# A change to a kernel

A Trainium2 kernel in raw Bass for eight cores. Each change is traced through the code before it is run; then its result is given, and at the end why.

## The inputs

From the reference program:

~~~python
kernel_name = 'mk_sandwich_d1_jaxref_1024_8fa582'
~~~

The reference program's inputs, by name, type and shape, before any split over the cores:

~~~text
L0_attn_x: float32 [8, 4096, 1024]
L0_ffn_slot_init: float32 [64, 1024]
L0_ffn_w1: float32 [2048, 512]
L0_ffn_b1: float32 [512]
L0_ffn_w2: float32 [512, 64]
L0_ffn_b2: float32 [64]
L0_ffn_tau: float32 [1]
L0_ffn_Wih: float32 [3072, 1024]
L0_ffn_Whh: float32 [3072, 1024]
L0_ffn_bih: float32 [3072]
L0_ffn_bhh: float32 [3072]
L0_ffn_wq: float32 [1024, 256]
L0_ffn_bq: float32 [256]
L0_ffn_wk: float32 [1024, 256]
L0_ffn_bk: float32 [256]
L0_ffn_wv: float32 [1024, 1024]
L0_ffn_bv: float32 [1024]
L0_ffn_ln_g: float32 [1024]
L0_ffn_ln_b: float32 [1024]
L0_ffn_wvp: float32 [1024, 1024]
L0_ffn_bvp: float32 [1024]
L0_ffn_wo: float32 [1024, 1024]
L0_ffn_bo: float32 [1024]
~~~

## The kernel

This version passes the check below. Parts that the changes do not touch are left out, as marked.

~~~python
import numpy as np
import ml_dtypes
import concourse.bass as bass
import concourse.mybir as mybir
from concourse.bass_utils import run_bass_kernel_spmd
from contextlib import ExitStack
F32 = mybir.dt.float32
BF16 = mybir.dt.bfloat16
AF = mybir.ActivationFunctionType
OP = mybir.AluOpType
AX = mybir.AxisListType.X
P = 128
NT = 32
NP = NT // 2
D = 1024
H = 512
NS = 64
DQ = 256
EPS = 1e-5
ROOT_EPS = EPS ** 0.5
NCORES = 8
NX1 = 5
GROUPS = (0, 1, 2, 3, 4, 6, 8, 10, 12, 16, 20, 24, 28, NT)
NX3 = 8
GC = 4
NW = 3
NSP = 4
NMID = 3
NCHUNK = 52
NG = NCHUNK // GC
ROWS = ("bhr", "bhz", "bhn", "bir", "biz", "bin", "bv", "g", "b", "bo")
NROW = 2 * len(ROWS) + 1
SELECT = {"r": ("bhr", "bir"), "z": ("bhz", "biz"), "hn": ("bhn",), "in": ("bin",), "bv": ("bv",),
          "g": ("g",), "b": ("b",), "bo0": 0, "bo1": 1, "b2": 2}
NSEL = len(SELECT)
def _build():
    nc = bass.Bass("TRN2", target_bir_lowering=False, dynamic_dma_scratch_size=4096)
    def din(name, shp, dt=F32):
        return nc.dram_tensor(name, shp, dt, kind="ExternalInput").ap()
    x_d = din("x", [NP, P, 2 * D])
    out_d = nc.dram_tensor("out", [NT * P, D], F32, kind="ExternalOutput").ap()
    w1a_d = din("w1a", [2, P, 2 * D])
    w1b_d = din("w1b", [2, P, 2 * D])
    w2_d = din("w2", [P, 4 * NS])
    b1_d = din("b1", [P, 4])
    tau_d = din("tau", [1])
    st_d = din("slotT", [P, 8 * NS])
    spk_d = din("slotP", [P, H])
    whh_d = din("whh", [3, 2, 2, P, 2 * D])
    wmid_d = din("wmid", [NG, 2, P, 2 * D])
    x2_d = nc.dram_tensor("x2", [NSP, P, 2 * D], F32, kind="Internal").ap()
    rows_d = din("rows", [NROW, H])
    bqk_d = din("bqk", [P, 12])
    cmat_d = din("c_mat", [P, 4 * P], BF16)
    ce2_d = din("c_e2", [P, NT])
    cps_d = din("c_ps", [P, P])
    csel_d = din("c_sel", [NS, NSEL * P], BF16)
    out_r = out_d.rearrange("(j p) c -> p j c", p=P)
    def row(ap, n, parts):
        return ap.rearrange("(o j) -> o j", o=1).broadcast_to((parts, n))
    es = ExitStack()
    with es:
        sbt = lambda name, shp, dt=F32: es.enter_context(nc.sbuf_tensor(name, shp, dt))
        sem = lambda name: es.enter_context(nc.semaphore(name))
        sb_x = sbt("sb_x", [P, NT * D])
        cmat = sbt("cmat", [P, 4 * P], BF16)
        c_e2 = sbt("ce2", [P, NT])
        alpha = sbt("alpha", [P, NT * NS], BF16)
        gh = sbt("gh", [P, 3 * H])
        sT = sbt("sT", [P, 8 * NS], BF16)
        w2 = sbt("w2_s", [P, 4 * NS], BF16)
        mv = sbt("mv", [P, NT * 2])
        nm = sbt("nm", [P, NT])
        r1 = sbt("r1", [P, NT])
        sq = sbt("sqs", [P, NT])
        s2 = sq
        vr = sbt("vr", [P, NT])
        r3 = vr
        half = sbt("half", [P, 4])
        nb = sbt("nb", [P, NT])
        tmp = sbt("tmp", [P, 8])
        smT = sbt("smT", [P, 8], BF16)
        smf = sbt("smf", [P, 8])
        b1c = sbt("b1c", [P, 4])
        hbias = sbt("hbias", [P, 4])
        brow = sbt("brow", [NS, H], BF16)
        csel = sbt("csel", [NS, NSEL * P], BF16)
        tau = sbt("tau_s", [P, 1])
        itau = sbt("itau", [P, 1])
        dnr = mv[:, 0:1]
        bn6 = sbt("bn6", [P, 24])
        bqk = sbt("bqk_s", [P, 12])
        wsl = sbt("wsl", [P, NW * GC * D], BF16)
        x1b = sbt("x1b", [P, NX1 * D], BF16)
        tri, upr, one, eye = (cmat[:, k * P:(k + 1) * P] for k in range(4))
        R0 = es.enter_context(nc.psum_tensor("R0", [P, D], F32))
        R1 = es.enter_context(nc.psum_tensor("R1", [P, D], F32))
        R2 = es.enter_context(nc.psum_tensor("R2", [P, D], F32))
        R3 = es.enter_context(nc.psum_tensor("R3", [P, D], F32))
        RR = [R0, R1, R2, R3]
        SI = R2[:, 0:H]
        XB = R2[:, H:D].bitcast(BF16)
        BA = R3[:, 0:H]
        BB = R3[:, H:D]
        SPARE = R0[:, H:D]
        DN = R1[:, 0:1]
        ea = ExitStack()
        sba = lambda name, shp, dt=F32: ea.enter_context(nc.sbuf_tensor(name, shp, dt))
        w1a = sba("w1a_s", [P, 8 * H], BF16)
        junk = sba("junk", [P, 2 * D], BF16)
        xT = sba("xT", [P, 2 * 8 * 2 * P], BF16)
        htb = sba("htb", [P, 4 * 2 * P], BF16)
        x3b = sba("x3b_s", [P, NX3 * D], BF16)
        db = sba("db", [P, 4 * NS])
        eb = db
        m8 = sba("m8", [P, 16])
        zb = sba("zb", [P, 4])
        rz = sba("rz", [P, 4])
        ea.close()
        w1b = x3b[:, 4 * D:4 * D + 8 * H]
        rowf = alpha[0:NS, 16 * NS:32 * NS].bitcast(F32)
        rowh = alpha[32:64, 8 * NS:16 * NS]
        xtail = sb_x[:, 24 * D:32 * D].bitcast(BF16)
        whh_at = (xtail[:, 0:8 * D], xtail[:, 8 * D:16 * D], wsl[:])
        em = ExitStack()
        sbm = lambda name, shp, dt=F32: em.enter_context(nc.sbuf_tensor(name, shp, dt))
        msl = sbm("msl", [P, NMID * GC * D], BF16)
        spk = x1b[:, 4 * D:5 * D].bitcast(F32)
        c_ps = sbm("cps", [P, P])
        aT = sbm("aT", [P, NP * P], BF16)
        siT = sbm("siT", [P, H], BF16)
        svd = sbm("svd", [P, D], BF16)
        snb = svd[:, 0:H]
        snT = svd[:, H:D]
        vb = siT
        svT = x1b[:, 4 * D:5 * D]
        svf = wsl[:, 8 * D:10 * D].bitcast(F32)
        qd = sbm("qd", [P, 2 * P], BF16)
        kTs = sbm("kTs", [P, 2 * NS], BF16)
        ebd = sbm("ebd", [P, P], BF16)
        ebT = sbm("ebT", [P, P], BF16)
        sm = sbm("smx", [P, 16])
        st3 = sbm("st3", [P, 4])
        em.close()
        pr = gh[:, 0:H]
        pz = gh[:, H:D]
        hn = gh[:, D:D + H]
        yv = pr
        def xs(j):
            return sb_x[:, j * D:(j + 1) * D]
        def x1s(j):
            return x1b[:, (j % NX1) * D:(j % NX1 + 1) * D]
        def x3s(j):
            return x3b[:, (j % NX3) * D:(j % NX3 + 1) * D]
        def pair(p):
            return sb_x[:, 2 * p * D:2 * (p + 1) * D]
        def slot(g):
            if NW <= g < NW + NSP:
                return pair(g - NW).bitcast(BF16)
            ten, k = ((wsl, g) if g < NW else (x1b, 0) if g == 7 else (msl, g - 8) if g < 11 else (wsl, g - 11))
            return ten[:, k * GC * D:(k + 1) * GC * D]
        def wch(c):
            return slot(c // GC)[:, (c % GC) * D:(c % GC + 1) * D]
        xTv = xT[:].rearrange("p (u c t k) -> p u c t k", u=2, t=2, k=P)
        s_xin = {a: sem(f"xin{a}") for a in (0, 1, *range(2, NT, 2))}
        s_wm = [sem(f"wm{g}") for g in range(NG)]
        s_whh = [[sem(f"whh{g}{u}") for u in range(2)] for g in range(3)]
        s_spill = [sem(f"spill{p}") for p in range(NSP)]
        s_back = [sem(f"back{p}") for p in range(NSP)]
        s_rows = [sem(f"rows{k}") for k in range(2)]
        (s_st, s_w1a, s_w1b, s_w2, s_cmat, s_e2, s_tau, s_b1, s_sel, s_bqk, s_spk, s_ps, s_out) = (
            sem(f"d_{n}") for n in ("st", "w1a", "w1b", "w2", "cmat", "e2", "tau", "b1", "sel", "bqk",
                                    "spk", "ps", "out"))
        s_set, s_r1, s_s2, s_r3, s_x3 = (sem(n) for n in ("set", "r1", "s2", "r3", "x3"))
        s_x1 = [sem("x1even"), sem("x1odd")]
        s_bn, s_agg, s_var, s_nb, s_x2, s_xT = (sem(n) for n in ("bn", "agg", "var", "nb", "x2", "xT"))
        s_top, s_low, s_dist, s_wgt, s_al = (sem(n) for n in ("top", "low", "dist", "wgt", "al"))
        s_smT, s_bhi, s_brow, s_itau, s_hbias = (sem(n) for n in ("smT", "bhi", "brow", "itau", "hbias"))
        s_cum, s_tr, s_hA, s_hB, s_lg, s_si, s_gate, s_c0 = (
            sem(n) for n in ("cum", "tr", "hA", "hB", "lg", "si", "gate", "c0"))
        s_sqc, s_sqx, s_gA, s_gB, s_exp, s_gh = (
            sem(n) for n in ("sqc", "sqx", "gA", "gB", "exp", "gh"))
        (s_dn, s_siT0, s_pr, s_pz, s_pn, s_alT, s_snT0, s_qk, s_sc, s_pv, s_ebT0, s_sco, s_gb, s_psm, s_yT0, s_pvp, s_po) = (sem("m_" + n) for n in ("dn", "siT0", "pr", "pz", "pn", "alT", "snT0", "qk", "sc", "pv", "ebT0", "sco",
                                          "gb", "psm", "yT0", "pvp", "po"))
        (s_siT, s_ebd0, s_gates, s_snT, s_qk1, s_soft, s_norm, s_yT, s_svT, s_mean, s_svd0) = (
            sem("m_" + n) for n in ("siT", "ebd0", "gates", "snT", "qk1", "soft", "norm", "yT", "svT", "mean", "svd0"))
        (s_tr_r, s_tr_z, s_tr_n, s_aT, s_eb, s_vb, s_msq, s_svf, s_svd1, s_yrs) = (
            sem("m_" + n) for n in ("tanh_r", "tanh_z", "tanh_n", "aT", "eb", "vb", "msq", "svf", "svd1",
                                    "yrs"))
        s_tp, s_tq, s_tv, s_ts, s_tf = (sem("t_" + n) for n in ("prod", "sqr", "var", "scale", "sum"))
        def group(j):
            return max(k for k, a in enumerate(GROUPS) if a <= j)
        def xin(j):
            return s_xin[j if j < 2 else j - j % 2]
        NQ = NT // 4
        LOAD_AT = {2: (2,), 4: (0, 1, 3), 5: (4, 5, 6), 7: (7,)}
        GATE_AT = {4: 0, 6: 1, 8: 2}
        turns = list(range(2 * NSP, NT)) + list(range(2 * NSP))
        def a_bank(i):
            return {NP - 3: R0[:, 0:H], NP - 2: R0[:, H:D], NP - 1: R1[:, H:D]}.get(i, BA)
        def b_bank(i):
            return R1[:, 0:H] if i == NP - 2 else BB
        def LG(i):
            return R0[:, 0:2 * NS] if i == NP - 1 else BA[:, 0:2 * NS]
        def by4(ap):
            return ap.rearrange("p (t s) -> p t s", s=NS)
        def sp_program(s):
            def load_x(a, n):
                o = a % 2 * D
                s.dma_start(out=sb_x[:, a * D:(a + n) * D], in_=x_d[a // 2, :, o:o + n * D]).then_inc(s_xin[a], 16)
            load_x(0, 1)
            load_x(1, 1)
            load_x(2, 2)
            load_x(4, 2)
            load_x(6, 2)
            s.wait_ge(s_w1a, 16)
            for a in range(8, 24, 2):
                load_x(a, 2)
            def spill(p):
                s.wait_ge(s_x2, 2 * p + 2)
                s.dma_start(out=x2_d[p], in_=pair(p)).then_inc(s_spill[p], 16)
            for g in range(2):
                s.wait_ge(s_gate, g + 1)
                load_x(24 + 4 * g, 2)
                load_x(26 + 4 * g, 2)
            for p in range(NSP):
                spill(p)
            s.dma_start(out=bqk[:], in_=bqk_d).then_inc(s_bqk, 16)
            s.wait_ge(s_cum, NT)
            s.dma_start(out=spk, in_=spk_d).then_inc(s_spk, 16)
            s.wait_ge(s_al, NP // 2)
            s.wait_ge(s_si, NT)
            s.wait_ge(s_sqx, NT)
            s.dma_start(out=c_ps[:], in_=cps_d).then_inc(s_ps, 16)
            for p in range(NSP):
                s.wait_ge(s_spill[p], 16)
                if p == 0:
                    s.wait_ge(s_pz, 2)
                elif p < 3:
                    s.wait_ge(s_pn, p)
                else:
                    s.wait_ge(s_qk, 1)
                s.wait_ge(s_wm[12], 16)
                s.dma_start(out=pair(p), in_=x2_d[p]).then_inc(s_back[p], 16)
            for u, j in enumerate(turns):
                s.wait_ge(s_tf, u + 1)
                s.dma_start(out=out_r[:, j, :], in_=xs(j)).then_inc(s_out, 16)
            s.wait_ge(s_out, 16 * NT)
        def pool_program(g):
            def load(name_sem, out, in_):
                g.dma_start(out=out, in_=in_).then_inc(name_sem, 16)
            def load_group(name_sem, out, in_):
                load(name_sem, out.rearrange("p (k c) -> p k c", c=2 * D), in_.rearrange("k p c -> p k c"))
            def load_whh(n):
                for u in range(2):
                    load_group(s_whh[n][u], whh_at[n][:, u * GC * D:(u + 1) * GC * D], whh_d[n, u])
            def stats_pow(k):
                a, b = GROUPS[k], GROUPS[k + 1]
                g.wait_ge(s_var, k + 1)
                g.tensor_tensor(r1[:, a:b], r1[:, a:b], half[:, 0:b - a], op=OP.pow).then_inc(s_r1, 1)
            def make_x1(j):
                if not 0 <= j < NT:
                    return
                if j in GROUPS:
                    g.wait_ge(s_r1, group(j) + 1)
                if j >= NX1:
                    g.wait_ge(s_cum, j - NX1 + 3)
                g.tensor_scalar(x1s(j), xs(j), nm[:, j:j + 1], r1[:, j:j + 1],
                                op0=OP.add, op1=OP.mult).then_inc(s_x1[j % 2], 1)
            def scale2(j):
                if not 0 <= j < NT:
                    return
                g.wait_ge(s_sqc, j + 1)
                g.tensor_tensor(s2[:, j:j + 1], s2[:, j:j + 1], half[:, 0:1], op=OP.pow).then_inc(s_s2, 1)
            def root3(j):
                if not 0 <= j < NT:
                    return
                g.wait_ge(s_sqx, j + 1)
                g.tensor_tensor(r3[:, j:j + 1], r3[:, j:j + 1], half[:, 0:1], op=OP.pow).then_inc(s_r3, 1)
            def make_x3(j):
                if not 0 <= j < NT:
                    return
                g.wait_ge(s_r3, j + 1)
                if j == 4:
                    g.wait_ge(s_c0, 1)
                if j >= NX3:
                    g.wait_ge(s_si, j - NX3 + 1)
                g.tensor_scalar(x3s(j), xs(j), nm[:, j:j + 1], r3[:, j:j + 1],
                                op0=OP.add, op1=OP.mult).then_inc(s_x3, 1)
            load(s_st, sT[:], st_d)
            g.memset(rowf, 0.0).then_inc(s_set, 1)
            g.memset(half[:], -0.5).then_inc(s_set, 1)
            g.memset(brow[:], 0.0).then_inc(s_set, 1)
            g.wait_ge(s_xin[0], 16)
            load_group(s_w1a, w1a[:], w1a_d)
            load_group(s_w1b, w1b, w1b_d)
            load(s_w2, w2[:], w2_d)
            g.wait_ge(s_set, 3)
            stats_pow(0)
            make_x1(0)
            stats_pow(1)
            make_x1(1)
            scale2(0)
            stats_pow(2)
            make_x1(2)
            scale2(1)
            stats_pow(3)
            make_x1(3)
            root3(0)
            make_x3(0)
            root3(1)
            scale2(2)
            stats_pow(4)
            make_x1(4)
            scale2(3)
            make_x3(1)
            make_x1(5)
            root3(2)
            make_x3(2)
            scale2(4)
            root3(3)
            load_whh(0)
            stats_pow(5)
            scale2(5)
            make_x1(6)
            root3(4)
            make_x1(7)
            make_x3(3)
            scale2(6)
            stats_pow(6)
            make_x3(4)
            make_x1(8)
            scale2(7)
            root3(5)
            make_x3(5)
            stats_pow(7)
            scale2(8)
            load_whh(1)
            root3(6)
            make_x1(9)
            make_x1(10)
            make_x3(6)
            root3(7)
            make_x3(7)
            scale2(9)
            scale2(10)
            make_x1(11)
            root3(8)
            stats_pow(8)
            make_x1(12)
            make_x3(8)
            make_x1(13)
            make_x1(14)
            scale2(11)
            root3(9)
            for q in range(1, NQ):
                for n in LOAD_AT.get(q, ()):
                    p = n - NW
                    if n == 7:
                        g.wait_ge(s_cum, NT)
                    elif p >= 0:
                        g.wait_ge(s_spill[p], 16)
                        g.wait_ge(s_sqx, 2 * p + 2)
                        g.wait_ge(s_x3, 2 * p + 2)
                    elif n < 2:
                        g.wait_ge(s_gate, 3)
                    load_group(s_wm[n], slot(n), wmid_d[n])
                root3(4 * q + 6)
                scale2(4 * q + 8)
                make_x3(4 * q + 5)
                make_x1(4 * q + 11)
                make_x3(4 * q + 6)
                if 4 * q + 12 < NT:
                    stats_pow(group(4 * q + 12))
                root3(4 * q + 7)
                scale2(4 * q + 9)
                make_x3(4 * q + 7)
                scale2(4 * q + 10)
                make_x1(4 * q + 12)
                make_x1(4 * q + 13)
                root3(4 * q + 8)
                make_x3(4 * q + 8)
                if q == 1:
                    load_whh(2)
                scale2(4 * q + 11)
                make_x1(4 * q + 14)
                root3(4 * q + 9)
            g.wait_ge(s_hA, NP)
            load_group(s_wm[8], slot(8), wmid_d[8])
            g.wait_ge(s_lg, NP)
            load_group(s_wm[9], slot(9), wmid_d[9])
            g.wait_ge(s_si, NT)
            load_group(s_wm[10], slot(10), wmid_d[10])
            for n in (11, 12):
                g.wait_ge(s_pr, n - 10)
                load_group(s_wm[n], slot(n), wmid_d[n])
            g.wait_ge(s_norm, 6)
            g.tensor_tensor(sm[:, 10:11], sm[:, 9:10], half[:, 0:1], op=OP.pow).then_inc(s_yrs, 1)
            for u, j in enumerate(turns):
                g.wait_ge(s_tq, u + 1)
                g.tensor_scalar(s2[:, j:j + 1], sq[:, j:j + 1], EPS, 1.0, op0=OP.add, op1=OP.mult).then_inc(s_tv, 1)
                g.wait_ge(s_tv, u + 1)
                g.tensor_tensor(s2[:, j:j + 1], s2[:, j:j + 1], half[:, 0:1], op=OP.pow).then_inc(s_ts, 1)
        def dve_program(v):
            def halves(j):
                if not 0 <= j < NT:
                    return
                b = bn6[:, (j % 2) * 12:(j % 2) * 12 + 12]
                v.wait_ge(xin(j), 16)
                v.bn_stats(b[:, 0:6], sb_x[:, j * D:j * D + H])
                v.bn_stats(b[:, 6:12], sb_x[:, j * D + H:(j + 1) * D]).then_inc(s_bn, 1)
            def moments(j):
                if not 0 <= j < NT:
                    return
                v.wait_ge(s_bn, j + 1)
                v.bn_aggr(mv[:, 2 * j:2 * j + 2], bn6[:, (j % 2) * 12:(j % 2) * 12 + 12]).then_inc(s_agg, 1)
            def scales(k):
                a, b = GROUPS[k], GROUPS[k + 1]
                mvp = mv[:, 2 * a:2 * b].rearrange("p (t k) -> p t k", k=2)
                v.wait_ge(s_agg, b)
                v.tensor_scalar(r1[:, a:b], mvp[:, :, 1], EPS, None, op0=OP.add)
                v.tensor_scalar(nm[:, a:b], mvp[:, :, 0], -1.0, None, op0=OP.mult).then_inc(s_var, 1)
                v.tensor_scalar(nb[:, a:b], mvp[:, :, 0], -1.0 / 32.0, ROOT_EPS / 32.0,
                                op0=OP.mult, op1=OP.add).then_inc(s_nb, 1)
            def make_x2(j):
                if not 0 <= j < NT:
                    return
                v.wait_ge(s_s2, j + 1)
                v.scalar_tensor_tensor(xs(j), RR[j % 2][:], s2[:, j:j + 1], xs(j),
                                       op0=OP.mult, op1=OP.add).then_inc(s_x2, 1)
            def evac_t(j):
                if not 0 <= j < NT:
                    return
                v.wait_ge(s_tr, j + 1)
                v.tensor_copy(xTv[:, j // 2 % 2, :, j % 2, :],
                              XB.rearrange("p (c k) -> p c k", k=P)).then_inc(s_xT, 1)
            def top8(i):
                if not 0 <= i < NP:
                    return
                v.wait_ge(s_lg, i + 1)
                if i == NP - 1:
                    v.wait_ge(s_dist, 2 * i)
                for t2 in range(2):
                    v.max(out=m8[:, 8 * t2:8 * t2 + 8], in_=LG(i)[:, t2 * NS:(t2 + 1) * NS]).then_inc(s_top, 1)
            def lower(i):
                if not 0 <= i < NP:
                    return
                for t2 in range(2):
                    o = (2 * (i % 2) + t2) * NS
                    v.wait_ge(s_top, 2 * i + t2 + 1)
                    v.tensor_scalar(db[:, o:o + NS], LG(i)[:, t2 * NS:(t2 + 1) * NS],
                                    m8[:, 8 * t2 + 7:8 * t2 + 8], -1e30, op0=OP.is_lt, op1=OP.mult).then_inc(s_low, 1)
            def distance(i):
                if not 0 <= i < NP:
                    return
                for t2 in range(2):
                    o = (2 * (i % 2) + t2) * NS
                    v.wait_ge(s_low, 2 * i + t2 + 1)
                    v.scalar_tensor_tensor(db[:, o:o + NS], LG(i)[:, t2 * NS:(t2 + 1) * NS],
                                           m8[:, 8 * t2:8 * t2 + 1], db[:, o:o + NS],
                                           op0=OP.subtract, op1=OP.add).then_inc(s_dist, 1)
            def weigh_sum(i):
                if 0 <= i < NP and i % 2:
                    v.wait_ge(s_exp, i // 2 + 1)
                    v.tensor_reduce(zb[:], by4(eb[:]), axis=AX, op=OP.add).then_inc(s_wgt, 1)
            def weigh_over(i):
                if 0 <= i < NP and i % 2:
                    v.wait_ge(s_wgt, 2 * (i // 2) + 1)
                    v.reciprocal(rz[:], zb[:]).then_inc(s_wgt, 1)
            def weigh(i):
                if 0 <= i < NP and i % 2:
                    k = i // 2
                    v.wait_ge(s_wgt, 2 * k + 2)
                    v.tensor_tensor(by4(alpha[:, 4 * k * NS:4 * (k + 1) * NS]), by4(eb[:]),
                                    rz[:].unsqueeze(2).broadcast_to((P, 4, NS)), op=OP.mult).then_inc(s_al, 1)
            def slot_mean():
                v.wait_ge(s_st, 16)
                v.tensor_reduce(smf[:], by4(sT[:]), axis=AX, op=OP.add).then_inc(s_smT, 1)
                v.wait_ge(s_smT, 1)
                v.tensor_scalar(smT[:], smf[:], 1.0 / NS, None, op0=OP.mult).then_inc(s_smT, 1)
            def bias_rows():
                v.wait_ge(s_set, 3)
                v.wait_ge(s_rows[0], 16)
                v.wait_ge(s_rows[1], 16)
                v.tensor_copy(brow[0:32, :], rowf[0:32, :]).then_inc(s_brow, 1)
                v.tensor_copy(rowh, rowf[32:64, :]).then_inc(s_bhi, 1)
                v.wait_ge(s_bhi, 1)
                v.tensor_tensor(brow[32:64, :], rowf[32:64, :], rowh, op=OP.subtract).then_inc(s_brow, 1)
            def tau_row():
                v.wait_ge(s_tau, 16)
                v.tensor_reduce(tmp[:, 0:1], tau[:], axis=AX, op=OP.max,
                                apply_absolute_value=True).then_inc(s_itau, 1)
                v.wait_ge(s_itau, 1)
                v.tensor_scalar(tmp[:, 1:2], tmp[:, 0:1], 0.1, None, op0=OP.add).then_inc(s_itau, 1)
                v.wait_ge(s_itau, 2)
                v.reciprocal(itau[:], tmp[:, 1:2]).then_inc(s_itau, 1)
            def hidden_bias():
                v.wait_ge(s_c0, 1)
                v.wait_ge(s_b1, 16)
                v.tensor_tensor(hbias[:], SI[:, 0:4], b1c[:], op=OP.add).then_inc(s_hbias, 1)
            slot_mean()
            halves(0)
            moments(0)
            scales(0)
            halves(1)
            moments(1)
            scales(1)
            bias_rows()
            halves(2)
            moments(2)
            scales(2)
            halves(3)
            moments(3)
            make_x2(0)
            scales(3)
            make_x2(1)
            halves(4)
            halves(5)
            moments(4)
            moments(5)
            scales(4)
            make_x2(2)
            evac_t(0)
            halves(6)
            moments(6)
            make_x2(3)
            halves(7)
            evac_t(1)
            tau_row()
            moments(7)
            make_x2(4)
            scales(5)
            halves(8)
            evac_t(2)
            make_x2(5)
            halves(9)
            moments(8)
            hidden_bias()
            moments(9)
            scales(6)
            halves(10)
            halves(11)
            moments(10)
            evac_t(3)
            make_x2(6)
            moments(11)
            top8(0)
            scales(7)
            lower(0)
            evac_t(4)
            make_x2(7)
            distance(0)
            halves(12)
            evac_t(5)
            moments(12)
            make_x2(8)
            halves(13)
            moments(13)
            top8(1)
            halves(14)
            lower(1)
            halves(15)
            distance(1)
            moments(14)
            evac_t(6)
            weigh_sum(1)
            moments(15)
            make_x2(9)
            weigh_over(1)
            scales(8)
            halves(16)
            make_x2(10)
            for q in range(1, NQ - 2):
                weigh(2 * q - 1)
                moments(4 * q + 12)
                evac_t(4 * q + 3)
                halves(4 * q + 13)
                moments(4 * q + 13)
                top8(2 * q)
                halves(4 * q + 14)
                lower(2 * q)
                moments(4 * q + 14)
                distance(2 * q)
                make_x2(4 * q + 7)
                halves(4 * q + 15)
                evac_t(4 * q + 4)
                make_x2(4 * q + 8)
                moments(4 * q + 15)
                if 4 * q + 12 < NT:
                    scales(group(4 * q + 12))
                top8(2 * q + 1)
                evac_t(4 * q + 5)
                lower(2 * q + 1)
                distance(2 * q + 1)
                halves(4 * q + 16)
                evac_t(4 * q + 6)
# ... lines 597 to 627 left out
            v.wait_ge(s_siT, 2)
            v.wait_ge(s_si, NT)
            v.wait_ge(s_sqx, NT)
            v.tensor_scalar(snb, SI, dnr, None, op0=OP.mult).then_inc(s_siT, 1)
            def turned(dst):
                xv = XB[:, 0:4 * P].rearrange("p (k h s) -> p k h s", h=2, s=NS)
                return dst.rearrange("p (h k s) -> p k h s", h=2, k=4), xv
# ... lines 635 to 637 left out
            v.tensor_copy(*turned(siT[:])).then_inc(s_siT, 1)
            v.wait_ge(s_pr, 2)
            v.wait_ge(s_gh, 3)
            v.tensor_tensor(pr, BA, pr, op=OP.add).then_inc(s_gates, 1)
            v.wait_ge(s_tr_r, 1)
            v.scalar_tensor_tensor(hn, pr, 1.0, hn, op0=OP.add, op1=OP.mult).then_inc(s_gates, 1)
            v.wait_ge(s_pz, 2)
            v.tensor_tensor(pz, BB, pz, op=OP.add).then_inc(s_gates, 1)
            v.wait_ge(s_pn, 2)
            v.wait_ge(s_gates, 2)
            v.scalar_tensor_tensor(hn, hn, 0.5, R0[:, 0:H], op0=OP.mult, op1=OP.add).then_inc(s_gates, 1)
# ... lines 649 to 660 left out
            v.tensor_copy(*turned(snT)).then_inc(s_snT, 1)
            v.wait_ge(s_qk, 1)
            v.wait_ge(s_bqk, 16)
            for k in range(2):
# ... lines 665 to 710 left out
            v.wait_ge(s_mean, 1)
            v.tensor_scalar(svd[:, 0:H], svf[:, 0:H], sm[:, 13:14], None, op0=OP.add).then_inc(s_svd0, 1)
            for u, j in enumerate(turns):
                v.wait_ge(s_ts, u + 1)
                if j < 2 * NSP and j % 2 == 0:
                    v.wait_ge(s_back[j // 2], 16)
                v.scalar_tensor_tensor(xs(j), RR[u % 4][:], s2[:, j:j + 1], xs(j),
                                       op0=OP.mult, op1=OP.add).then_inc(s_tf, 1)
        def act_program(a):
            def load(name_sem, out, in_):
                a.dma_start(out=out, in_=in_).then_inc(name_sem, 16)
            def sq_c(j):
                if not 0 <= j < NT:
                    return
                if j == 0:
                    a.wait_ge(s_e2, 16)
                else:
                    a.wait_ge(s_sqc, j)
                a.wait_ge(s_cum, j + 1)
                a.activation(junk[:, 0:D], RR[j % 2][:], AF.Square, scale=1.0 / 32.0, bias=c_e2[:, j:j + 1],
                             accum_out=sq[:, j:j + 1]).then_inc(s_sqc, 1)
            def sq_x(j):
                if not 0 <= j < NT:
                    return
                a.wait_ge(s_x2, j + 1)
                if j in GROUPS:
                    a.wait_ge(s_nb, group(j) + 1)
                if j:
                    a.wait_ge(s_sqx, j)
                a.activation(junk[:, D:2 * D], xs(j), AF.Square, scale=1.0 / 32.0, bias=nb[:, j:j + 1],
                             accum_out=vr[:, j:j + 1]).then_inc(s_sqx, 1)
            def gelu(bank, jc):
                for q in range(2):
                    t = a.activation(htb[:, (jc + q) * 2 * P:(jc + q + 1) * 2 * P], bank[:, q * 2 * P:(q + 1) * 2 * P],
                                     AF.Gelu, bias=hbias[:, jc + q:jc + q + 1])
                return t
            def gelu_a(i):
                if 0 <= i < NP:
                    a.wait_ge(s_hA, i + 1)
                    if i == 0:
                        a.wait_ge(s_hbias, 1)
                    gelu(a_bank(i), 0).then_inc(s_gA, 1)
            def gelu_b(i):
                if 0 <= i < NP:
                    a.wait_ge(s_hB, i + 1)
                    if i == NP - 1:
                        a.wait_ge(s_lg, NP - 1)
                    gelu(b_bank(i), 2).then_inc(s_gB, 1)
            def exps(k):
                if k == 0:
                    a.wait_ge(s_itau, 3)
                a.wait_ge(s_dist, 4 * k + 4)
                a.activation(eb[:], db[:], AF.Exp, scale=itau[:]).then_inc(s_exp, 1)
            def keep_gate(g):
                a.wait_ge(s_gate, g + 1)
                a.activation(gh[:, g * H:(g + 1) * H], BB, AF.Identity).then_inc(s_gh, 1)
            a.preload_act_table(AF.Gelu)
            load(s_cmat, cmat[:], cmat_d)
# ... lines 769 to 847 left out
            def keep_alpha_t(q):
                a.wait_ge(s_alT, q + 1)
                a.activation(aT[:, 4 * q * P:4 * (q + 1) * P], SPARE.bitcast(BF16)[:, 0:4 * P],
                             AF.Identity).then_inc(s_aT, 1)
# ... lines 852 to 864 left out
            for h in range(2):
                a.wait_ge(s_po, h + 1)
                a.activation(svf[:, h * H:(h + 1) * H], R0[:, h * H:(h + 1) * H], AF.Identity,
                             accum_out=sm[:, 11 + h:12 + h]).then_inc(s_svf, 1)
            a.wait_ge(s_mean, 1)
            a.activation(svd[:, H:D], svf[:, H:D], AF.Identity, bias=sm[:, 13:14]).then_inc(s_svd1, 1)
            for u, j in enumerate(turns):
                a.wait_ge(s_tp, u + 1)
                if u:
# ... lines 874 to 876 left out
        def pe_program(e):
            def cumsum(j):
                if not 0 <= j < NT:
                    return
                R = RR[j % 2]
# ... lines 882 to 886 left out
                if j >= 1:
                    for h in range(2):
                        e.matmul(R[:, h * H:(h + 1) * H], one, x1s(j - 1)[:, h * H:(h + 1) * H],
                                 start=(j == 1), stop=False, skip_group_check=True)
                else:
                    e.wait_ge(s_cmat, 16)
                e.wait_ge(s_x1[j % 2], j // 2 + 1)
# ... lines 894 to 896 left out
            def trans(j):
                if not 0 <= j < NT:
                    return
                e.wait_ge(s_x3, j + 1)
                if j:
                    e.wait_ge(s_xT, j)
                for dc in range(8):
                    t = e.transpose(XB[:, dc * P:(dc + 1) * P], x3s(j)[:, dc * P:(dc + 1) * P], eye)
                t.then_inc(s_tr, 1)
            def hidden(i, bank, jcs):
                for q, jc in enumerate(jcs):
                    ob = bank[:, q * 2 * P:(q + 1) * 2 * P]
                    for dc in range(8):
                        t = e.matmul(ob, w1a[:, dc * H + jc * P:dc * H + (jc + 1) * P],
                                     xT[:, (8 * (i % 2) + dc) * 2 * P:(8 * (i % 2) + dc + 1) * 2 * P],
                                     start=(q == 0 and dc == 0), stop=(dc == 7), skip_group_check=True)
                return t
            def hidden_a(i):
# ... lines 915 to 917 left out
                if i == NP - 3:
                    e.wait_ge(s_x2, NT - 1)
                elif i > NP - 3:
                    e.wait_ge(s_x2, NT)
                elif i:
                    e.wait_ge(s_dist, 2 * i)
                else:
                    e.wait_ge(s_w1a, 16)
                hidden(i, a_bank(i), (0, 1)).then_inc(s_hA, 1)
            def hidden_b(i):
                if not 0 <= i < NP:
                    return
                e.wait_ge(s_xT, 2 * i + 2)
                if i in GATE_AT:
                    e.wait_ge(s_gh, GATE_AT[i] + 1)
                if i == NP - 2:
                    e.wait_ge(s_x2, NT)
                elif i == NP - 1:
                    e.wait_ge(s_gB, NP - 2)
                hidden(i, b_bank(i), (2, 3)).then_inc(s_hB, 1)
            def logits(i):
# ... lines 939 to 946 left out
                if NP - 3 <= i < NP - 1:
                    e.wait_ge(s_dist, 2 * i)
                k = list(SELECT).index("b2")
                e.matmul(LG(i)[:, 0:2 * NS], csel[:, k * P:(k + 1) * P], brow[:, 0:2 * NS], start=True, stop=False,
                         skip_group_check=True)
                for t2 in range(2):
                    for jc in range(4):
                        t = e.matmul(LG(i)[:, t2 * NS:(t2 + 1) * NS],
                                     htb[:, jc * 2 * P + t2 * P:jc * 2 * P + (t2 + 1) * P],
                                     w2[:, jc * NS:(jc + 1) * NS], start=False, stop=(jc == 3),
                                     skip_group_check=True)
                t.then_inc(s_lg, 1)
            def slot_in(j):
                if not 0 <= j < NT:
                    return
                if j % 4 == 0:
                    e.wait_ge(s_al, j // 4 + 1)
                for h in range(2):
                    t = e.matmul(SI[h * NS:(h + 1) * NS, :], alpha[:, j * NS:(j + 1) * NS],
                                 x3s(j)[:, h * H:(h + 1) * H], start=(j == 0), stop=(j == NT - 1),
                                 skip_group_check=True)
                t.then_inc(s_si, 1)
            def add_rows(out, what, first=True):
                k = list(SELECT).index(what)
                return e.matmul(out, csel[:, k * P:(k + 1) * P], brow[:], start=first, stop=False,
                                skip_group_check=True)
            def gate_h(g):
                add_rows(BB, ("r", "z", "hn")[g])
                for dc in range(8):
                    if dc % GC == 0:
                        e.wait_ge(s_whh[g][dc // GC], 16)
                    for h in range(2):
                        t = e.matmul(BB[h * NS:(h + 1) * NS, :], sT[:, dc * NS:(dc + 1) * NS],
                                     whh_at[g][:, dc * D + h * H:dc * D + (h + 1) * H], start=False, stop=(dc == 7),
                                     skip_group_check=True)
                t.then_inc(s_gate, 1)
            def const_sum():
                e.wait_ge(s_w1b, 16)
                e.wait_ge(s_smT, 2)
                for jc in range(4):
                    for dc in range(8):
                        t = e.matmul(SI[:, jc:jc + 1], w1b[:, dc * H + jc * P:dc * H + (jc + 1) * P], smT[:, dc:dc + 1],
                                     start=(jc == 0 and dc == 0), stop=(dc == 7), skip_group_check=True)
                t.then_inc(s_c0, 1)
            def busy(n, bank):
                for _ in range(n):
                    e.matmul(bank, one, cmat[:], start=True, stop=True, skip_group_check=True)
            def weight_sum(tiles):
                for j in tiles:
                    for h in range(2):
                        t = e.matmul(DN[h * NS:(h + 1) * NS, :], alpha[:, j * NS:(j + 1) * NS], one[:, 0:1],
                                     start=(j == 0), stop=(j == NT - 1), skip_group_check=True)
                t.then_inc(s_dn, 1)
# ... lines 1000 to 1076 left out
            def proj(bank, lhs, c0, done, a=0, b=8, first=False):
                for dc in range(a, b):
                    if dc % GC == 0:
                        e.wait_ge(s_wm[(c0 + dc) // GC], 16)
                    for h in range(2):
                        t = e.matmul(bank[h * NS:(h + 1) * NS, :], lhs[:, dc * NS:(dc + 1) * NS],
                                     wch(c0 + dc)[:, h * H:(h + 1) * H], start=(first and dc == 0),
                                     stop=(dc == 7), skip_group_check=True)
                    if dc % GC == GC - 1:
                        t.then_inc(done, 1)
            def alpha_t(q):
                if q:
                    e.wait_ge(s_aT, q)
                for k in range(4):
                    t = e.transpose(SPARE.bitcast(BF16)[:, k * P:(k + 1) * P],
                                    alpha[:, (4 * q + k) * P:(4 * q + k + 1) * P], eye)
                t.then_inc(s_alT, 1)
            def turn(src, done):
                for k in range(4):
                    t = e.transpose(XB[:, k * P:(k + 1) * P], src[:, k * P:(k + 1) * P], eye)
                t.then_inc(done, 1)
# ... lines 1098 to 1100 left out
            e.wait_ge(s_siT, 4)
            proj(BA, siT, 0, s_pr, first=True)
            proj(BB, siT, 8, s_pz, first=True)
            proj(R0[:, 0:H], siT, 16, s_pn)
            alpha_t(0)
            e.wait_ge(s_gates, 3)
# ... lines 1107 to 1111 left out
            e.wait_ge(s_snT, 1)
            e.wait_ge(s_wm[6], 16)
            for m in range(4):
                for dc in range(8):
                    o = (dc % 2) * H + m * P
                    t = e.matmul(R0[:, m * NS:(m + 1) * NS], wch(24 + dc // 2)[:, o:o + P],
                                 snT[:, dc * NS:(dc + 1) * NS], start=(m == 0 and dc == 0), stop=(dc == 7),
                                 skip_group_check=True)
            t.then_inc(s_qk, 1)
            alpha_t(2)
            proj(BA, snT, 28, s_pv, 0, GC)
# ... lines 1123 to 1151 left out
            busy(3, BB)
            e.wait_ge(s_wm[9], 16)
            e.wait_ge(s_wm[10], 16)
            e.wait_ge(s_yT, 1)
            for m in range(8):
# ... lines 1157 to 1163 left out
            for h in range(2):
                for dc in range(8):
                    if dc % GC == 0:
                        e.wait_ge(s_wm[(44 + dc) // GC], 16)
                        e.wait_ge(s_svT, dc // GC + 1)
                    t = e.matmul(R0[:, h * H:(h + 1) * H], svT[:, dc * P:(dc + 1) * P],
                                 wch(44 + dc)[:, h * H:(h + 1) * H], start=False, stop=(dc == 7),
                                 skip_group_check=True)
                t.then_inc(s_po, 1)
            e.wait_ge(s_svd0, 1)
            e.wait_ge(s_svd1, 1)
            for u, j in enumerate(turns):
                R = RR[u % 4]
# ... lines 1177 to 1185 left out
        def _(s):
            sp_program(s)
        @blk.gpsimd
        def _(g):
            pool_program(g)
        @blk.vector
        def _(v):
            dve_program(v)
        @blk.scalar
        def _(a):
            act_program(a)
        @blk.tensor
        def _(e):
            pe_program(e)
# ... lines 1200 to 1218 left out
def _chunks(w):
    return np.ascontiguousarray(w.reshape(8, P, w.shape[1]))
def kernel(**inputs):
# ... lines 1222 to 1238 left out
    shared = {
# ... lines 1240 to 1245 left out
        "rows": np.concatenate([f["bhh"], f["bih"]] + [f[k] for k in ("bv", "ln_g", "ln_b", "bo")]
                               + [np.tile(f["b2"], H // NS)]).reshape(NROW, H),
# ... lines 1248 to 1250 left out
    in_maps = [dict(shared, x=by_pair(x[c])) for c in range(NCORES)]
    res = run_bass_kernel_spmd(nc, in_maps, core_ids=list(range(NCORES)))
    return np.stack([r["out"] for r in res.results], axis=0)
~~~

## The check

Each version is built for the chip and then run in the instruction-level simulator with its race detector on. The run must end, and the outputs must be finite and agree with the reference within bounds. A version can fail by a data race, a semaphore race, a deadlock, NaN or inf, wrong values, a read of memory that it has not written, or a refusal by the build. The simulator fills memory that was never written with NaN and refuses most reads of bytes that still belong to an earlier tile.

## Change 1, to the kernel above

~~~diff
--- before.py
+++ after.py
@@ -24,7 +24,8 @@
 NX3 = 8
 GC = 4
 NW = 3
-NSP = 4
+NSP = 2
+GX = NW + NSP
 NMID = 3
 NCHUNK = 52
 NG = NCHUNK // GC
@@ -107,10 +108,10 @@
         ea = ExitStack()
         sba = lambda name, shp, dt=F32: ea.enter_context(nc.sbuf_tensor(name, shp, dt))
         w1a = sba("w1a_s", [P, 8 * H], BF16)
+        xT = sba("xT", [P, 2 * 8 * 2 * P], BF16)
+        x3b = sba("x3b_s", [P, NX3 * D], BF16)
         junk = sba("junk", [P, 2 * D], BF16)
-        xT = sba("xT", [P, 2 * 8 * 2 * P], BF16)
         htb = sba("htb", [P, 4 * 2 * P], BF16)
-        x3b = sba("x3b_s", [P, NX3 * D], BF16)
         db = sba("db", [P, 4 * NS])
         eb = db
         m8 = sba("m8", [P, 16])
@@ -134,7 +135,7 @@
         snT = svd[:, H:D]
         vb = siT
         svT = x1b[:, 4 * D:5 * D]
-        svf = wsl[:, 8 * D:10 * D].bitcast(F32)
+        svf = gh[:, 0:D]
         qd = sbm("qd", [P, 2 * P], BF16)
         kTs = sbm("kTs", [P, 2 * NS], BF16)
         ebd = sbm("ebd", [P, P], BF16)
@@ -155,9 +156,12 @@
         def pair(p):
             return sb_x[:, 2 * p * D:2 * (p + 1) * D]
         def slot(g):
-            if NW <= g < NW + NSP:
+            if NW <= g < GX:
                 return pair(g - NW).bitcast(BF16)
-            ten, k = ((wsl, g) if g < NW else (x1b, 0) if g == 7 else (msl, g - 8) if g < 11 else (wsl, g - 11))
+            if g == GX + 7:
+                return pair(0).bitcast(BF16)
+            ten, k = ((wsl, g) if g < NW else (x1b, 0) if g == GX else (msl, g - GX - 1) if g < GX + 4
+                      else (wsl, g - GX - 4))
             return ten[:, k * GC * D:(k + 1) * GC * D]
         def wch(c):
             return slot(c // GC)[:, (c % GC) * D:(c % GC + 1) * D]
@@ -193,9 +197,9 @@
         def xin(j):
             return s_xin[j if j < 2 else j - j % 2]
         NQ = NT // 4
-        LOAD_AT = {2: (2,), 4: (0, 1, 3), 5: (4, 5, 6), 7: (7,)}
+        LOAD_AT = {2: (2,), 4: (0, 1, 3), 5: (4,), 7: (GX,)}
         GATE_AT = {4: 0, 6: 1, 8: 2}
-        turns = list(range(2 * NSP, NT)) + list(range(2 * NSP))
+        turns = list(range(2 * NSP, NT)) + [2, 3, 0, 1]
         def a_bank(i):
             return {NP - 3: R0[:, 0:H], NP - 2: R0[:, H:D], NP - 1: R1[:, H:D]}.get(i, BA)
         def b_bank(i):
@@ -232,15 +236,12 @@
             s.wait_ge(s_si, NT)
             s.wait_ge(s_sqx, NT)
             s.dma_start(out=c_ps[:], in_=cps_d).then_inc(s_ps, 16)
-            for p in range(NSP):
+            for p in (1, 0):
                 s.wait_ge(s_spill[p], 16)
+                s.wait_ge(s_pn, 1)
+                s.wait_ge(s_wm[12], 16)
                 if p == 0:
-                    s.wait_ge(s_pz, 2)
-                elif p < 3:
-                    s.wait_ge(s_pn, p)
-                else:
-                    s.wait_ge(s_qk, 1)
-                s.wait_ge(s_wm[12], 16)
+                    s.wait_ge(s_po, 2)
                 s.dma_start(out=pair(p), in_=x2_d[p]).then_inc(s_back[p], 16)
             for u, j in enumerate(turns):
                 s.wait_ge(s_tf, u + 1)
@@ -356,7 +357,7 @@
             for q in range(1, NQ):
                 for n in LOAD_AT.get(q, ()):
                     p = n - NW
-                    if n == 7:
+                    if n == GX:
                         g.wait_ge(s_cum, NT)
                     elif p >= 0:
                         g.wait_ge(s_spill[p], 16)
@@ -386,14 +387,17 @@
                 make_x1(4 * q + 14)
                 root3(4 * q + 9)
             g.wait_ge(s_hA, NP)
-            load_group(s_wm[8], slot(8), wmid_d[8])
-            g.wait_ge(s_lg, NP)
-            load_group(s_wm[9], slot(9), wmid_d[9])
-            g.wait_ge(s_si, NT)
-            load_group(s_wm[10], slot(10), wmid_d[10])
-            for n in (11, 12):
-                g.wait_ge(s_pr, n - 10)
-                load_group(s_wm[n], slot(n), wmid_d[n])
+            load_group(s_wm[GX + 1], slot(GX + 1), wmid_d[GX + 1])
+            load_group(s_wm[GX + 2], slot(GX + 2), wmid_d[GX + 2])
+            g.wait_ge(s_si, NT - 4)
+            load_group(s_wm[GX + 3], slot(GX + 3), wmid_d[GX + 3])
+            for k in (1, 2):
+                g.wait_ge(s_pr, k)
+                load_group(s_wm[GX + 3 + k], slot(GX + 3 + k), wmid_d[GX + 3 + k])
+            g.wait_ge(s_pz, 1)
+            load_group(s_wm[GX + 6], slot(GX + 6), wmid_d[GX + 6])
+            g.wait_ge(s_pz, 2)
+            load_group(s_wm[GX + 7], slot(GX + 7), wmid_d[GX + 7])
             g.wait_ge(s_norm, 6)
             g.tensor_tensor(sm[:, 10:11], sm[:, 9:10], half[:, 0:1], op=OP.pow).then_inc(s_yrs, 1)
             for u, j in enumerate(turns):
~~~

### Trace

1. The diff in order.
 - NSP goes 4→2 and GX=5 is new. This shrinks `x2_d`, `s_spill` and `s_back` to two pairs.
 - `ea` order becomes w1a, xT, x3b, junk, htb, db.
 - `svf` moves from wsl to `gh[:, 0:D]`.
 - `slot` maps 3,4→pairs 0,1; 5→x1b; 6–8→msl; 9–11→wsl 0–2; 12→pair 0.
 - LOAD_AT and `turns` are renumbered.
 - SP restores pair 1 then pair 0, with waits on s_pn, s_wm[12] and s_po.
 - The Pool branch tests GX.
 - The Pool tail loads groups 6–12 with waits s_hA 16, s_si 28, s_pr 1 and 2, s_pz 1 and 2. The s_lg 16 and s_si 32 waits go.

2. Arena bytes, counted from the `ea` base. w1a is 0–8192, xT 8192–16384, x3b 16384–32768, junk 32768–36864, htb 36864–38912, db from 38912. The sizes are the same, so the total is unchanged. In `em`, msl is 0–24576, c_ps 24576–25088, aT to 29184, siT to 30208, svd to 32256, qd to 32768, kTs to 33024, ebd to 33280, ebT to 33536, sm to 33600, st3 to 33616. So msl part 0 is w1a, part 1 is exactly xT, and part 2 is x3b tiles-slots 0–3. c_ps through qd lie on x3 slots 4–7, and kTs through st3 on the first half of junk.

3. Group numbers against chunks. pr reads chunks 0–7 (groups 0,1), pz 8–15 (2,3), pn 16–23 (4,5), qk 24–27 (6), pv 28–35 (7,8). The next block, after waits on s_wm[9] and s_wm[10], fits chunks 36–43 (9,10), and the last reads 44–51 (11,12). Every index 0..12 has a slot, and each gets one load: LOAD_AT covers 2, 0, 1, 3, 4, 5, the tail 6, 7, 8, 9, 10, 11, 12. No s_wm wait is left unfed.

4. Is group 6 into w1a safe at s_hA 16? This load and wait match the old group 8, on the same bytes. hidden_b reads w1a too, so for the passing kernel to be race-free the last hidden_b must come ahead of the sixteenth s_hA increment. The Trainium skill says matmuls complete in program order. Closed on that deduction, since the call order is in left-out lines.

5. Is group 7 safe with no s_lg wait? It fills 8192–16384, exactly xT. The printed readers of xT are the matmuls in `hidden`, each of which also reads w1a, so step 4 covers them. The writer evac_t signals s_xT, which hidden_b awaits at 2*i+2=32 for i=15. The s_lg wait protected htb, once at 20480–22528 under msl part 2; htb now lies above 33616. The removed wait has nothing left to protect.

6. Group 8 at `s_si, NT - 4`. Slots 0–3 last hold tiles 24–27, read by trans and slot_in. s_si ≥ 28 means slot_in(0..27) completed, and slot_in(24) waits s_al 7, which needs logits built from trans(27). Tiles 28–31 sit in slots 4–7, bytes 24576–32768, untouched by this load. A boundary of s_si 27 would miss tile 27; 28 is exact.

7. c_ps now lies on slot 4. SP waits s_al 8, s_si 32 and s_sqx 32 before it, so it closes. DVE waits s_si 32 before snb and siT. aT is written after s_alT 1, and alpha_t(0) follows the PE wait on s_siT 4, which is past s_si 32.

8. Can ebd, sm or kTs be written while sq_c still writes junk? Some of those writers are unseen. In the passing kernel these bytes were x3 slot 5, so their writers had to be ordered behind slot_in(29). That instruction sits behind s_al 8, hence x3(31), hence s_sqx 32, hence s_x2 32, s_s2 32 and s_sqc 32. All junk writes are over by then, so the move inherits a sufficient order.

9. wsl reuse. Group 9 goes to wsl 0 after s_pr 1 (chunks 0–3 read), group 10 to wsl 1 after s_pr 2. Group 11 goes to wsl 2 after s_pz 1: chunks 8–11 were group 2, and proj increments at dc=3. Group 12 goes to pair 0 after s_pz 2, when chunks 12–15 (group 3) are read. Each holds.

10. svf had to leave wsl 2, since group 11 fills bytes 8D..12D. Its new home is F32, 1024 columns, the right width, over pr and pz. ACT writes it after s_po 1 and 2. Are yv or pz still needed? pz feeds the gates before snT. yv is pr and appears to feed the normalisation before yT, and PE reaches the po matmuls only past s_yT and s_svT. The yv readers are in DVE/ACT lines left out, so a late residual read cannot be excluded; the shown chain gives none. hn starts at D and is not overlapped.

11. Restores. For p=1 the waits are spill 1, s_pn 1 (group 4, chunks 16–19, read) and s_wm[12]. For p=0 there is also s_po 2, after both halves have read chunks 48–51 in pair 0. The s_wm[12] wait also orders load and restore. Is there a cycle? Pool's group 12 needs s_pz 2, PE's po needs s_wm[12] and svT, and neither needs s_back nor an output DMA. s_tf comes later. No cycle.

12. `turns` is 4..31, 2, 3, 0, 1: 28+4=32 entries, each tile once, matching 16*NT. At u=28, j=2 waits s_back[1]; j=3 follows on the same queue; at u=30, j=0 waits s_back[0]. In the printed loops the semaphore counts and RR banks use u. Tiles 4–7 are no longer overwritten: slot names only pairs 0,1, so their x2 values survive. make_x2 on them is covered by the DVE wait s_sqx 32.

13. LOAD_AT by hand. q=4, n=3, p=0 waits s_spill[0], s_sqx 2, s_x3 2. q=5, n=4, p=1 waits spill 1 and 4, 4. q=7, n=5 takes the GX branch before p=2 could index past s_spill, with s_cum 32; x1b part 0 is bytes 0..4D, clear of spk at 4D. SP's two spills follow the same gate loads, so Pool progress is unchanged.

14. Weighing. No printed access lacks an order. The riskiest new access is group 8 over x3 slots 0–3 at s_si 28, closed by slot_in's increment and NX3=8. The remaining doubt is svf over pr and pz with the readers unseen. The forecast is that the check passes.

Verdict before the run: it passes the check (chance of passing: 87 in 100).

### Result

The version passed the check. It also gave the right result on a Trainium2 chip.

## Why change 1 passed

A near version failed with a data race:

~~~text
RaceCondition: Single-core race (core 0)
WRITE(wsl) without proper synchronization with prior op READ(wsl) which is PE instruction #1556, but this WRITE is only synchronized with PE instructions through #1555.
Prior Instruction I-3676 :  PE Matmult out=[dt.float32@R0_set+512:[[1024, 128], [1, 512]]] in=[dt.bfloat16@wsl_set+8704:[[12288, 128], [1, 512]], dt.bfloat16@x1b_set+4096:[[5120, 128], [1, 128]]] start_tensor_calc=False stop_tensor_calc=False tile_size=(128, 128) tile_position=(0, 0) 
[cut]
~~~

From that version to this one:

~~~diff
--- before.py
+++ after.py
@@ -136,5 +136,5 @@
         vb = siT
         svT = x1b[:, 4 * D:5 * D]
-        svf = wsl[:, 8 * D:10 * D].bitcast(F32)
+        svf = gh[:, 0:D]
         qd = sbm("qd", [P, 2 * P], BF16)
         kTs = sbm("kTs", [P, 2 * NS], BF16)
~~~

The place most easily broken was `svf`. After the change `slot(11)` is `wsl` part 2, elements 8192 to 12287, and the last projection reads chunks 44 to 47 there in both passes, `h` = 0 and `h` = 1. ACT waits `s_po` for `h + 1`, so its first evacuation starts after pass 0 alone.

The near version kept `svf` on `wsl[:, 8 * D:10 * D]`. Its first half covers bf16 elements 8192 to 9215. The message names a PE read at `wsl_set+8704` with output at `R0_set+512`: 8192 + 512, chunk 44's right half, the first matmul of pass 1. PE was ordered only through #1555, which fits the last matmul of pass 0, the one that raises `s_po`. The writer is cut off; it is likely the first `svf` activation.

`svf = gh[:, 0:D]` removes the overlap, and no weight group lives in `gh`. In the earlier kernel `wsl` part 2 held group 2, chunks 8 to 11, already used for `pz`; groups 11 and 12 sat in parts 0 and 1.

The rule comes from the message and the code: a wait on a matmul's increment covers PE's matmuls up to the awaited increment, not later reads of the same bytes.

The trace in hindsight. The forecast was right. Step 10 decided it: it saw that `svf` "had to leave wsl 2, since group 11 fills" that part, and that ACT writes after `s_po` 1 and 2. It did not spell out that pass 1 still reads chunk 44 after `s_po` 1.

Step 5 gives a wrong reason. In the earlier kernel the `s_lg` wait stood directly before group 9, into `msl` part 1, which lay on `junk` and the first half of `xT`; `htb` lay under part 2, whose load also waited for `s_si` 32, and that already implies every logits pass. Its conclusion stands, because part 1 is now exactly `xT` and step 4's order covers it. Steps 10 and 13 also write "bytes" for 8D..12D and 0..4D, which are bf16 element offsets; the overlaps they draw are unaffected. The layout in step 2 recounts: `st3` ends at 33616, `htb` now starts at 36864, and `kTs` formerly lay on x3 slot 5.

Steps 4, 8 and 10 leaned on left-out lines: the order of the hidden calls, the writers of `ebd`, `sm` and `kTs`, and the readers of `yv`. The pass settles these for the simulator's detector; the chip run shows a right result.

To carry over. When weight groups are moved to other slots, check every scratch alias of those slots: if the scratch is written between two passes over the same weights, a wait on the first pass does not protect the second pass's reads.
